# A change to a kernel

A Trainium2 kernel in Tile for eight cores. Each change is traced through the code before it is run; then its result is given, and at the end why.

## The kernel

This version passes the check below.

~~~python
import contextlib
from concourse import mybir
import concourse.bass as bass
from concourse.masks import make_identity, make_upper_triangular
G = [list(range(8))]
AF = mybir.ActivationFunctionType
ALU = mybir.AluOpType
BF = mybir.dt.bfloat16
F32 = mybir.dt.float32
F16 = mybir.dt.float16
I32 = mybir.dt.int32
NOSYNC = mybir.DependencyInfo(mybir.DependencyClass.NoSync, mybir.DependencyReason.DATA)
L, D, H, NE = 112, 512, 1024, 8
T = 375
NIMG = 257
TT = [(0, 128), (128, 128), (256, 119)]
SHIFT = 1024.0
MARK = 4096.0
CAP = 32
MAIN = 8 * CAP
OVS = [32, 64, 128]
WX = ["q", "k_img", "k", "v_img", "v"]
def input_shard_spec():
    s = ("core_a", "core_b", "hbm")
    spec = {"x": (s, None, None), "ctx_2048": (s, None, None)}
    for n, d in (("W1", 3), ("b1", 2), ("W2", 3), ("b2", 2), ("W3", 3)):
        spec["L0_ffn_" + n] = (s,) + (None,) * (d - 1)
    for n in WX:
        spec["L0_xattn_%s_w" % n] = (s, None)
    return spec
def kernel(tc, ins, outs):
    nc = tc.nc
    A = {k[len("L0_xattn_"):]: v for k, v in ins.items() if k.startswith("L0_xattn_")}
    Fp = {k[len("L0_ffn_"):]: v for k, v in ins.items() if k.startswith("L0_ffn_")}
    with tc.sbuf_pool(name="sb", bufs=1) as sb, tc.sbuf_pool(name="wk", bufs=3) as wk, \
            tc.psum_pool(name="ps", bufs=8) as pp:
        wt = {nm: sb.tile([128, 8, 4, 64], BF, name="wt_" + nm) for nm in WX[:3]}
        wtv = sb.tile([128, 8, 2, 4, 64], BF, name="wtv")
        xg = [sb.tile([L, 8, 256], BF, name="xg%d" % i) for i in range(2)]
        mall = sb.tile([L, 8, NE], BF, name="mall")
        mallr = sb.tile([L, 8, NE], BF, name="mallr")
        goty = [sb.tile([128, D], BF, name="goty%d" % k) for k in range(2)]
        goto = sb.tile([128, OVS[-1] // 16, D], BF, name="goto")
        res = [sb.tile([L, 8, 256], BF, name="res%d" % i) for i in range(2)]
        lands = [wt[nm][:] for nm in WX[:3]] + [wtv[:], mall[:], mallr[:], goto[:]] \
            + [t[:] for p in (xg, res, goty) for t in p]
        with tc.collective(replica_groups=G, shared_outs=lands, sems=15) as cc:
            body(nc, tc, cc, ins, outs, A, Fp, sb, wk, pp, wt, wtv, xg, mall, mallr, goty, goto, res)
def body(nc, tc, cc, ins, outs, A, Fp, sb, wk, pp, wt, wtv, xg, mall, mallr, goty, goto, res):
    sems = list(cc.sems)
    gota = [wt[nm][0:L].rearrange("p r c o -> p r (c o)") for nm in ("q", "k_img")]
    xgr = res
    def bank(dt=F32):
        return pp.tile([128, 512 if dt == F32 else 1024], dt, name="bank", tag="bank")
    def send(dst, src, sem, **kw):
        return cc.remote_dma_broadcast_einops(dst, src, remote_sem=sem, **kw)
    AG = dict(repeat="R p f -> S p R f")
    A2A = dict(rearrange="R p S f -> S p R f")
    nc.scalar.preload_act_table_set("natural_log_exp_and_others")
    own = sb.tile([128, 3, D], BF, name="own")
    xb = sb.tile([L + 1, D], BF, name="xb")
    x = xb[0:L]
    ctx = sb.tile([128, 3, D], BF, name="ctx")
    cd = ins["ctx_2048"][0]
    def load_own(q, i):
        q.dma_start(out=own[64 * (i % 2):64 * (i % 2) + 64, i // 2, :], in_=A[WX[i] + "_w"][:, :])
    load_own(nc.sync, 0)
    load_own(nc.scalar, 1)
    nc.sync.dma_start(out=x, in_=ins["x"][0])
    load_own(nc.scalar, 2)
    nc.scalar.dma_start(out=ctx[:, 0:2, :], in_=cd[0:256].rearrange("(a p) c -> p a c", p=128))
    nc.sync.dma_start(out=ctx[0:119, 2, :], in_=cd[256:375])
    qrow = sb.tile([4, 128], BF, name="qrow")
    groups = [[("kib", A["k_img_b"], 4), ("nki", A["norm_k_img_w"], 4), ("nq", A["norm_q_w"], 4),
               ("kb", A["k_b"], 4), ("nk", A["norm_k_w"], 4)],
              [("vb", A["v_b"], 4), ("vib", A["v_img_b"], 4), ("ob", A["o_b"], 4),
               ("b1", Fp["b1"][0], 8), ("b2", Fp["b2"][0], 8)]]
    ident = sb.tile([128, 128], BF, name="ident")
    make_identity(nc, ident[:])
    iot = sb.tile([L, 128], F16, name="iot")
    pick = sb.tile([4, 4, L], BF, name="pick")
    nc.gpsimd.memset(pick[:], 1.0)
    nc.gpsimd.affine_select(out=pick[:], in_=pick[:], compare_op=ALU.is_equal, fill=0.0, base=0,
                            pattern=[[-1, 4], [0, L]], channel_multiplier=1)
    early = nc.gpsimd.iota(iot[:], [[1, 128]], base=-int(SHIFT), channel_multiplier=0,
                           allow_small_or_imprecise_dtypes=True)
    rows, R = [], {}
    with tc.issue_after(early.ins):
        nc.gpsimd.dma_start(out=qrow[:], in_=A["q_b"].rearrange("(a p) -> a p", p=128))
    for g, items in enumerate(groups):
        t = sb.tile([sum(n for _, _, n in items), 128], BF, name="rows%d" % g)
        r0 = 0
        for i, (nm, ap, n) in enumerate(items):
            with tc.issue_after(early.ins):
                (nc.sync if g or i > 2 else nc.gpsimd).dma_start(out=t[r0:r0 + n, :], in_=ap.rearrange("(a p) -> a p", p=128))
            R[nm] = (g, r0)
            r0 += n
        rows.append(t)
        if g == 0:
            load_own(nc.sync, 3)
            load_own(nc.sync, 4)
    wo = sb.tile([128, 4, D], BF, name="wo")
    nc.sync.dma_start(out=wo[:], in_=A["o_w"].rearrange("(a p) c -> p a c", p=128))
    wg = sb.tile([128, 4, NE], BF, name="wg")
    nc.sync.dma_start(out=wg[:], in_=Fp["Wg"].rearrange("(a p) n -> p a n", p=128))
    nc.sync.dma_start(out=xb[L:L + 1, :], in_=A["o_b"].rearrange("(a p) -> a p", a=1))
    bgrow = sb.tile([1, NE], BF, name="bgrow")
    nc.sync.dma_start(out=bgrow[:], in_=Fp["bg"].rearrange("(a p) -> a p", a=1))
    b3 = sb.tile([NE, D], BF, name="b3")
    nc.sync.dma_start(out=b3[:], in_=Fp["b3"][:, :])
    ones = sb.tile([128, 512], BF, name="ones")
    nc.vector.memset(ones[:], 1.0)
    inv512 = sb.tile([128, 128], BF, name="inv512")
    nc.vector.memset(inv512[:], 1.0 / 512)
    inv16 = sb.tile([128, 1], BF, name="inv16")
    nc.vector.memset(inv16[:], 1.0 / 16)
    epsq = sb.tile([128, 1], F32, name="epsq")
    nc.vector.memset(epsq[:], 1e-6)
    epsk = sb.tile([128, 1], F32, name="epsk")
    nc.vector.memset(epsk[:], 32e-6)
    epsl = sb.tile([128, 1], F32, name="epsl")
    nc.vector.memset(epsl[:], 1e-5)
    def fill(n, after=None):
        warm = bank()
        with tc.issue_after(after.ins) if after is not None else contextlib.nullcontext():
            for _ in range(n):
                last = nc.tensor.matmul(warm[:], ones[:, 0:128], ones[:], start=True, stop=True)
        return last
    fill(5)
    def rsqrt(out, in_, eps, n):
        t = wk.tile([128, L], F32, name="lnv")
        tt = t[0:n, 0:in_.shape[1]]
        nc.scalar.activation(tt, in_, AF.Ln, bias=eps[0:n])
        nc.scalar.activation(out, tt, AF.Exp, scale=-0.5)
    U = sb.tile([128, 128], BF, name="U")
    make_upper_triangular(nc, U[:], 1.0, diag=False)
    na = len(OVS) + 2
    thr = sb.tile([1, na - 1], F32, name="thr")
    for k, n in enumerate(OVS + [896]):
        nc.vector.memset(thr[:, k:k + 1], float(n))
    def layernorm(xin, xout):
        st = wk.tile([L, 6], F32, name="bnst")
        mv = wk.tile([L, 2], F32, name="bnmv")
        nc.vector.bn_stats(st[:], xin)
        nc.vector.bn_aggr(mv[:], st[:])
        rs = wk.tile([L, 1], F32, name="bnrs")
        with tc.issue_after(snt[1].ins):
            rsqrt(rs[:], mv[:, 1:2], epsl, L)
        nc.vector.tensor_scalar(xout, xin, mv[:, 0:1], rs[:], ALU.subtract, ALU.mult)
    snd = sb.tile([128, 6, 4, 64], BF, name="snd")
    snt = []
    incs = []
    def turn(i, after):
        r0 = 64 * (i % 2)
        pb = bank(BF)
        with tc.issue_after(after.ins) if after is not None else contextlib.nullcontext():
            for c in range(4):
                tr = nc.tensor.transpose(pb[:, c * 64:(c + 1) * 64], own[r0:r0 + 64, i // 2, c * 128:(c + 1) * 128],
                                         ident[r0:r0 + 64, r0:r0 + 64])
        snt.append((nc.scalar.copy if i in (0, 1, 3) else nc.vector.tensor_copy)(
            snd[:, i], pb[:, 0:256].rearrange("p (c o) -> p c o", c=4)))
        return tr
    def send_weights(i):
        t = wt[WX[i]] if i < 3 else wtv
        src = snd[:, i].rearrange("p c o -> p (c o)") if i < 3 else snd[:, 3:5].rearrange("p w c o -> p (w c o)")
        dst = t[:].rearrange("p r c o -> p r (c o)") if i < 3 else t[:].rearrange("p r w c o -> p r (w c o)")
        incs.append(send(dst, src, sems[i], **AG))
    tr = None
    for i in range(3):
        tr = fill(1, turn(i, tr))
        send_weights(i)
    def project(dst, nm, o, rhs, first=True, last=True):
        for c in range(4):
            for j in range(2):
                nc.tensor.matmul(dst[64 * j:64 * j + 64], wt[nm][:, 2 * o + j, c, :], rhs[:, c, :],
                                 start=(first and c == 0), stop=(last and c == 3))
    xn = sb.tile([L, D], BF, name="xn")
    layernorm(x, xn[:])
    pb = bank(BF)
    for c in range(4):
        nc.tensor.transpose(pb[:, c * 128:c * 128 + L], xn[:, c * 128:(c + 1) * 128], ident[0:L, 0:L])
    xnT = sb.tile([128, 4, L], BF, name="xnT")
    nc.vector.tensor_copy(xnT[:], pb[:, 0:512].rearrange("p (c l) -> p c l", c=4)[:, :, 0:L])
    ctxT = sb.tile([128, 4, 384], BF, name="ctxT")
    for i, (t0, n) in enumerate(TT):
        pb = bank(BF)
        for c in range(4):
            nc.tensor.transpose(pb[:, c * 128:c * 128 + n], ctx[0:n, i, c * 128:(c + 1) * 128], ident[0:n, 0:n])
        nc.vector.tensor_copy(ctxT[:, :, t0:t0 + n], pb[:, 0:512].rearrange("p (c l) -> p c l", c=4)[:, :, 0:n])
    pb = bank(BF)
    for c in range(4):
        tr = nc.tensor.transpose(pb[:, c * 128:c * 128 + L], x[:, c * 128:(c + 1) * 128], ident[0:L, 0:L])
    for i in (3, 4):
        tr = turn(i, tr)
    send_weights(3)
    for i, t in enumerate([wt[nm] for nm in WX[:3]] + [wtv]):
        cc.wait_inc(sems[i], incs[i], acquire=[t[:]])
    weights_sent = cc.last_trigger
    fill(2, tr)
    ctxT2 = sb.tile([128, 4, 119], BF, name="ctxT2")
    nc.gpsimd.memset(ctxT2[:, :, 0:1], 0.0)
    nc.gpsimd.tensor_copy(ctxT2[:, :, 1:119], ctxT[:, :, 257:375])
    xT = sb.tile([128, 4, L], BF, name="xT")
    nc.scalar.copy(xT[:], pb[:, 0:512].rearrange("p (c l) -> p c l", c=4)[:, :, 0:L])
    w1 = sb.tile([128, 4, H], BF, name="w1")
    w2 = sb.tile([128, 8, H], BF, name="w2")
    w3 = sb.tile([128, 8, D], BF, name="w3")
    with tc.issue_after(weights_sent.ins):
        nc.gpsimd.dma_start(out=w1[:], in_=Fp["W1"][0].rearrange("(a p) c -> p a c", p=128))
        nc.gpsimd.dma_start(out=w2[:], in_=Fp["W2"][0].rearrange("(a p) c -> p a c", p=128))
        w3d = nc.gpsimd.dma_start(out=w3[:], in_=Fp["W3"][0].rearrange("(a p) c -> p a c", p=128))
    identb = sb.tile([L + 1, L], BF, name="identb")
    with tc.issue_after(w3d.ins):
        nc.gpsimd.memset(identb[:], 1.0)
        nc.gpsimd.affine_select(out=identb[:], in_=identb[:], compare_op=ALU.is_equal, fill=0.0, base=0,
                                pattern=[[-1, L]], channel_multiplier=1)
        nc.gpsimd.affine_select(out=identb[:], in_=identb[:], compare_op=ALU.is_gt, fill=1.0, base=L,
                                pattern=[[0, L]], channel_multiplier=-1)
    cols = [None, None]
    def make_cols(g):
        n = rows[g].shape[0]
        pb = bank(BF)
        nc.tensor.transpose(pb[:, 0:n], rows[g][:], ident[0:n, 0:n])
        cols[g] = sb.tile([128, n], F32, name="cols%d" % g)
        nc.vector.tensor_copy(cols[g][:], pb[:, 0:n])
        return pb
    def col(nm, o, n=1):
        g, r = R[nm]
        return cols[g][:, r + o:r + o + n]
    pq = bank()
    nc.tensor.matmul(pq[:, 0:4 * L], qrow[:], pick[:].rearrange("k o l -> k (o l)"), start=True, stop=False)
    for o in range(4):
        project(pq[:, o * L:(o + 1) * L], "q", o, xnT, first=False, last=(o == 3))
    make_cols(0)
    kbn = sb.tile([128, 4], F32, name="kbn")
    nc.vector.tensor_tensor(kbn[:], col("kib", 0, 4), col("nki", 0, 4), ALU.mult)
    sqq = sb.tile([128, 4, L], BF, name="sqq")
    nc.scalar.activation(sqq[:], pq[:, 0:4 * L], AF.Square)
    kT = sb.tile([128, 4, 384], BF, name="kT")
    sqk = sb.tile([128, 4, 384], BF, name="sqk")
    nc.gpsimd.memset(sqk[:, :, T:384], 1.0)
    pks = [bank() for _ in range(4)]
    rk = sb.tile([128, 3], F32, name="rk")
    PT = sb.tile([128, 3, 4, 4, L], BF, name="PT")
    def finish_q():
        pss = bank()
        for o in range(4):
            nc.tensor.matmul(pss[:, 0:L], inv512[:], sqq[:, o, :], start=(o == 0), stop=(o == 3))
        rq = sb.tile([128, L], F32, name="rq")
        rsqrt(rq[:], pss[:, 0:L], epsq, 128)
        for o in range(4):
            nc.vector.scalar_tensor_tensor(qT[:, o, :], pq[:, o * L:(o + 1) * L], col("nq", o), rq[:], ALU.mult, ALU.mult)
    qT = sb.tile([128, 4, L], BF, name="qT")
    def project_k(nm, bn, nn, a, b, inner=None):
        for o in range(4):
            pk = pks[o]
            project(pk[:, a:b], nm, o, ctxT[:, :, a:b])
            if o == 0 and inner is not None:
                inner()
            if a == 0:
                nc.scalar.activation(sqk[:, o, a:b], pk[:, a:b], AF.Square, bias=col(bn, o))
                if o % 2:
                    nc.scalar.activation(kT[:, o, a:b], pk[:, a:b], AF.Identity, scale=col(nn, o), bias=kbn[:, o:o + 1])
                else:
                    done = nc.vector.tensor_scalar(kT[:, o, a:b], pk[:, a:b], col(bn, o), col(nn, o), ALU.add, ALU.mult)
            else:
                kb = wk.tile([128, T - NIMG], F32, name="kb")
                nc.vector.tensor_scalar(kb[:], pk[:, a:b], col(bn, o), None, ALU.add)
                done = nc.vector.tensor_scalar(kT[:, o, a:b], kb[:], col(nn, o), None, ALU.mult)
                nc.gpsimd.tensor_tensor(sqk[:, o, a:b], kb[:], kb[:], ALU.mult)
        return done
    def key_scale(i0, i1):
        psk = bank()
        for i in range(i0, i1):
            for o in range(4):
                nc.tensor.matmul(psk[:, i:i + 1], sqk[:, o, i * 128:(i + 1) * 128], inv16[:], start=(o == 0), stop=(o == 3))
        rsqrt(rk[:, i0:i1], psk[:, i0:i1], epsk, 128)
    def scores(i):
        t0, n = TT[i]
        bk = [bank() for _ in range(4)]
        for o in range(4):
            for j in range(4):
                nc.tensor.matmul(bk[j][0:n, o * L:(o + 1) * L], kT[32 * j:32 * j + 32, o, t0:t0 + n],
                                 qT[32 * j:32 * j + 32, o, :], start=True, stop=True)
        for j in range(4):
            nc.scalar.activation(PT[0:n, i, j], bk[j][0:n, 0:4 * L], AF.Exp, scale=rk[0:n, i:i + 1])
    project_k("k_img", "kib", "nki", 0, NIMG, finish_q)
    key_scale(0, 2)
    scores(0)
    k_done = project_k("k", "kb", "nk", NIMG, T)
    key_scale(2, 3)
    scores(1)
    below = sb.tile([L, 8, 8], F16, name="below")
    nc.gpsimd.iota(below[:], [[-1, 8], [1, 8]], base=0, channel_multiplier=0, allow_small_or_imprecise_dtypes=True)
    lower = sb.tile([L, 1, 8], F32, name="lower")
    with tc.issue_after(k_done.ins):
        pid = nc.vector.partition_id()
        nc.vector.tensor_scalar(lower[:], below[:, bass.ds(pid, 1), :], 0.0, None, ALU.is_lt)
    pb = make_cols(1)
    obc = sb.tile([128, 4], BF, name="obc")
    nc.vector.tensor_copy(obc[:], pb[:, R["ob"][1]:R["ob"][1] + 4])
    vsum = sb.tile([128, 4], F32, name="vsum")
    nc.vector.tensor_tensor(vsum[:], col("vb", 0, 4), col("vib", 0, 4), ALU.add)
    V = sb.tile([128, 2, 16, 33], BF, name="V")
    nc.gpsimd.memset(V[:, :, :, 32:33], 1.0)
    V2 = sb.tile([128, 16, 66], BF, name="V2")
    nc.gpsimd.memset(V2[:, :, 32:33], 1.0)
    nc.gpsimd.memset(V2[:, :, 33:66], 0.0)
    nc.gpsimd.memset(V2[0:1, :, 65:66], 1.0)
    nc.gpsimd.memset(V2[0:1, :, 32:33], 0.0)
    for i in range(2):
        pv = bank()
        for c in range(4):
            nc.tensor.matmul(pv[:], ctxT[:, c, i * 128:(i + 1) * 128], wtv[:, :, 0, c, :],
                             start=(c == 0), stop=(c == 3))
        nc.vector.tensor_copy(V[:, i, :, 0:32], pv[:].rearrange("p (h d) -> p h d", d=32))
    scores(2)
    pv = bank()
    for c in range(4):
        nc.tensor.matmul(pv[0:1, :], ctxT[:, c, 256:257], wtv[:, :, 0, c, :], start=(c == 0), stop=(c == 3))
    nc.vector.tensor_copy(V2[0:1, :, 33:65], pv[0:1, :].rearrange("p (h d) -> p h d", d=32))
    pv = bank()
    for c in range(4):
        nc.tensor.matmul(pv[0:119, :], ctxT2[:, c, :], wtv[:, :, 1, c, :], start=(c == 0), stop=(c == 3))
    nc.vector.tensor_copy(V2[0:119, :, 0:32], pv[0:119, :].rearrange("p (h d) -> p h d", d=32))
    wto = sb.tile([128, 4, D], BF, name="wto")
    for hf in range(2):
        pb = bank(BF)
        for c in range(2):
            for o in range(4):
                k = hf * 2 + c
                nc.tensor.transpose(pb[:, c * 512 + o * 128:c * 512 + (o + 1) * 128], wo[:, o, k * 128:(k + 1) * 128],
                                    ident[:])
        nc.scalar.copy(wto[:, hf * 2:hf * 2 + 2, :], pb[:])
    def gate_base(pr):
        for c in range(4):
            nc.tensor.matmul(pr[0:L, 0:NE], xT[:, c, :], wg[:, c, :], start=(c == 0), stop=False)
            last = nc.tensor.matmul(pr[0:L, 0:NE], obc[:, c:c + 1].broadcast_to([128, L]), wg[:, c, :], start=False, stop=False)
        return last
    def residual(po):
        for hf in range(2):
            cs = slice(hf * 256, hf * 256 + 256)
            nc.tensor.matmul(po[hf][0:L, 0:256], identb[:], xb[:, cs], start=True, stop=False)
    attnT = sb.tile([128, 2, L], BF, name="attnT")
    attnT2 = sb.tile([128, 2, L], BF, name="attnT2")
    rz = sb.tile([L, 4, 8], F32, name="rz")
    bad = sb.tile([L, 1], F32, name="bad")
    x1 = sb.tile([L, D], F32, name="x1")
    xn2 = [sb.tile([L, 256], BF, name="xn2%d" % i) for i in range(2)]
    msk = sb.tile([L, NE], BF, name="msk")
    comb = sb.tile([L, NE], BF, name="comb")
    combT = sb.tile([NE, L], BF, name="combT")
    ats = []
    for o in range(4):
        pa = bank()
        for j in range(4):
            h = 4 * o + j
            c0 = j * 66
            nc.tensor.matmul(pa[0:L, c0:c0 + 66], PT[0:119, 2, j, o, :], V2[0:119, h, :], start=True, stop=False)
            for i in range(2):
                pvl = nc.tensor.matmul(pa[0:L, c0 + 33:c0 + 66], PT[:, i, j, o, :], V[:, i, h, :],
                                       start=False, stop=(i == 1))
        if o < 3:
            fill(1, pvl)
        pav = pa[0:L, 0:264].rearrange("p (g d) -> p g d", d=33)
        with tc.issue_after(norm.ins) if o else contextlib.nullcontext():
            nc.vector.reciprocal(rz[:, o, :], pav[:, :, 32])
        at = wk.tile([L, 2, 4, 32], BF, name="at", bufs=4)
        norm = nc.vector.tensor_tensor(at[:].rearrange("p k j d -> p j k d"),
                                pav[:, :, 0:32].rearrange("p (j k) d -> p j k d", k=2),
                                rz[:, o, :].rearrange("p (j k) -> p j k", k=2).unsqueeze(3).broadcast_to([L, 4, 2, 32]),
                                ALU.mult)
        ats.append(at)
    po = [bank() for _ in range(2)]
    with tc.issue_after(pvl.ins):
        residual(po)
    pg = bank()
    with tc.issue_after(pvl.ins):
        for c in range(4):
            for o in range(4):
                nc.tensor.matmul(pg[:, c * NE:(c + 1) * NE], wo[:, o, c * 128:(c + 1) * 128], wg[:, o, :],
                                 start=(o == 0), stop=(o == 3))
        for c in range(4):
            nc.tensor.matmul(pg[0:L, 32:40], ones[:, 0:L], wg[:, c, :], start=(c == 0), stop=(c == 3))
        nc.tensor.matmul(pg[0:L, 40:48], ones[0:1, 0:L], bgrow[:], start=True, stop=True)
    whl = sb.tile([128, 2, 4 * NE], BF, name="whl")
    csbg = sb.tile([L, 16], F32, name="csbg")
    with tc.issue_after(norm.ins):
        nc.vector.tensor_copy(whl[:, 0, :], pg[:, 0:32])
        nc.vector.tensor_tensor(whl[:, 1, :], pg[:, 0:32], whl[:, 0, :], ALU.subtract)
        nc.vector.tensor_scalar(csbg[:, 0:8], pg[0:L, 32:40], -1.0, None, ALU.mult)
        nc.vector.tensor_copy(csbg[:, 8:16], pg[0:L, 40:48])
    def after_attention(po, bad, mall, xg, sm):
        pbs = [bank() for _ in range(2)]
        for o in range(4):
            pb = pbs[o // 2]
            for k in range(2):
                tr = nc.tensor.matmul(pb[:, (o % 2) * 128:(o % 2) * 128 + L], ats[o][:, k].rearrange("p j d -> p (j d)"),
                                 ident[0:L, 0:L], start=(k == 0), stop=(k == 1))
        for o in range(2):
            nc.scalar.activation(attnT[:, o, :], pbs[0][:, o * 128:o * 128 + L], AF.Identity, bias=vsum[:, o:o + 1])
        nc.vector.tensor_tensor(attnT2[:], pbs[1][:, 0:256].rearrange("p (o l) -> p o l", o=2)[:, :, 0:L],
                                vsum[:, 2:4].unsqueeze(2).broadcast_to([128, 2, L]), ALU.add)
        pr = bank()
        with tc.issue_after(tr.ins):
            tr = gate_base(pr)
        def aT(c):
            return attnT[:, c, :] if c < 2 else attnT2[:, c - 2, :]
        st = wk.tile([L, 2, 6], F32, name="bnst2")
        for hf in range(2):
            cs = slice(hf * 256, hf * 256 + 256)
            with tc.issue_after(tr.ins):
                for c in range(4):
                    last = nc.tensor.matmul(po[hf][0:L, 0:256], aT(c), wto[:, c, cs], start=False, stop=(c == 3))
            nc.vector.bn_stats(st[:, hf, :], po[hf][0:L, 0:256])
        with tc.issue_after(last.ins):
            for c in range(4):
                for k in range(2):
                    last = nc.tensor.matmul(pr[0:L, 0:NE], aT(c), whl[:, k, c * NE:(c + 1) * NE], start=False,
                                            stop=(c == 3 and k == 1))
        fill(7, last)
        mv = wk.tile([L, 2], F32, name="bnmv")
        nc.vector.bn_aggr(mv[:], st[:].rearrange("p a b -> p (a b)"))
        rs = wk.tile([L, 1], F32, name="bnrs")
        rsqrt(rs[:], mv[:, 1:2], epsl, L)
        lg = wk.tile([L, NE], F32, name="lg")
        nc.vector.scalar_tensor_tensor(lg[:], csbg[:, 0:8], mv[:, 0:1], pr[0:L, 0:NE], ALU.mult, ALU.add)
        nmr = wk.tile([L, 1], F32, name="nmr")
        nm = nc.vector.scalar_tensor_tensor(nmr[:], mv[:, 0:1], -1.0, rs[:], ALU.mult, ALU.mult)
        with tc.issue_after(nm.ins):
            nc.vector.scalar_tensor_tensor(lg[:], lg[:], rs[:], csbg[:, 8:16], ALU.mult, ALU.add)
        mx = wk.tile([L, 8], F32, name="mx")
        nc.vector.max(mx[:], lg[:])
        ms = nc.vector.tensor_scalar(msk[:], lg[:], mx[:, 1:2], bad[:] if bad is not None else None, ALU.is_ge,
                                *([ALU.add] if bad is not None else []))
        nc.scalar.activation(xn2[0][:], po[0][0:L, 0:256], AF.Identity, scale=rs[:], bias=nmr[:])
        with tc.issue_after(ms.ins):
            nc.vector.tensor_scalar(xn2[1][:], po[1][0:L, 0:256], mv[:, 0:1], rs[:], ALU.subtract, ALU.mult)
        inc = [send(mall[:], msk[:], sems[sm], **AG)]
        inc += [send(xg[i][:], xn2[i][:], sems[sm + 1 + i], **AG) for i in range(2)]
        for hf in range(2):
            nc.scalar.copy(x1[:, hf * 256:hf * 256 + 256], po[hf][0:L, 0:256])
        cc.wait_inc(sems[sm], inc[0], acquire=[mall[:]])
        for i in range(2):
            cc.wait_inc(sems[sm + 1 + i], inc[1 + i], acquire=[xg[i][:]])
        return lg, mx
    def gate_weights(lg, mx, after):
        nmx = wk.tile([L, 1], F32, name="nmx")
        nc.vector.tensor_scalar(nmx[:], mx[:, 0:1], -1.0, None, ALU.mult)
        eg = wk.tile([L, NE], F32, name="eg")
        zg = wk.tile([L, 1], F32, name="zg")
        gexp = nc.scalar.activation(eg[:], lg[:], AF.Exp, bias=nmx[:], accum_out=zg[:])
        gl = nc.scalar.preload_act_table_set("gelu_and_others")
        tc.add_manual_dep(gl.ins, gexp.ins.name, NOSYNC, reason="table order")
        with tc.issue_after(after.ins) if after is not None else contextlib.nullcontext():
            rzg = wk.tile([L, 1], F32, name="rzg")
            nc.vector.reciprocal(rzg[:], zg[:])
            mk = wk.tile([L, NE], F32, name="mk")
            nc.vector.tensor_scalar(mk[:], lg[:], mx[:, 1:2], rzg[:], ALU.is_ge, ALU.mult)
            nc.vector.tensor_tensor(comb[:], mk[:], eg[:], ALU.mult)
    ok = wk.tile([L, 32], F32, name="ok")
    rzf = rz[:].rearrange("p o g -> p (o g)")
    nc.vector.tensor_scalar(ok[:], rzf, 1e-30, None, ALU.is_gt)
    nc.vector.scalar_tensor_tensor(ok[:], rzf, 1e20, ok[:], ALU.is_lt, ALU.mult)
    nc.vector.tensor_reduce(bad[:], ok[:], mybir.AxisListType.X, ALU.min)
    nc.vector.tensor_scalar(bad[:], bad[:], 0.5, MARK, ALU.is_lt, ALU.mult)
    lg, mx = after_attention(po, bad, mall, xg, 4)
    pn = bank()
    mallf = mall[:].rearrange("p s e -> p (s e)")
    nc.tensor.matmul(pn[0:L, 64:128], ones[0:L, 0:L], mallf, start=True, stop=True)
    rk_mm = nc.tensor.matmul(pn[0:L, 0:64], U[0:L, 0:L], mallf, start=True, stop=True)
    fill(3, rk_mm)
    rank = pn[0:L, 0:64].rearrange("p (s e) -> p s e", s=8)
    ov = sb.tile([L, 8, NE], F32, name="ov")
    nc.vector.tensor_scalar(ov[:], pn[0:L, 64:128].rearrange("p (s e) -> p s e", s=8), float(CAP), 0.0,
                            ALU.subtract, ALU.max)
    me = bass.ds(pid, 1)
    m = mall[:, :, me]
    rm = sb.tile([L, 8, 1], F32, name="rm")
    nc.vector.scalar_tensor_tensor(rm[:], m, -SHIFT, rank[:, :, me], ALU.mult, ALU.add)
    tot = sb.tile([1, NE], F32, name="tot")
    nc.vector.tensor_reduce(tot[:], ov[0:1].rearrange("p s e -> p e s"), mybir.AxisListType.X, ALU.add)
    mxt = sb.tile([1, 8], F32, name="mxt")
    nc.vector.max(mxt[:], tot[:])
    ge = sb.tile([1, na - 1], F32, name="ge")
    seli = sb.tile([1, 1], I32, name="seli")
    with nc.allow_low_precision("small integers"):
        nc.vector.tensor_scalar(ge[:], thr[:], mxt[:, 0:1], 0.0, ALU.is_lt, ALU.add, accum_out=seli[:])
    S = sb.tile([L, 2, 8, 16], BF, name="S")
    nc.vector.tensor_tensor(S[:], iot[:, 0:32].rearrange("p (k j) -> p k j", k=2).unsqueeze(2).broadcast_to([L, 2, 8, 16]),
                            rm[:, :, 0].unsqueeze(1).unsqueeze(3).broadcast_to([L, 2, 8, 16]), ALU.is_equal)
    part = sb.tile([L, 2, 8, 256], BF, name="part")
    xs = sb.tile([128, 4, 448], BF, name="xs")
    def xgc(xg, s, c):
        return xg[c // 2][:, s, (c % 2) * 128:(c % 2) * 128 + 128]
    def overflow_slot(out, rank, member, offset, n):
        mo = wk.tile([L, n], F32, name="mo")
        nc.vector.scalar_tensor_tensor(mo[:], rank, CAP - SHIFT, member, ALU.is_ge, ALU.mult)
        nc.vector.tensor_scalar(mo[:], mo[:], -4.0 * SHIFT, 4.0 * SHIFT - CAP, ALU.mult, ALU.add)
        nc.vector.tensor_tensor(out, rank, offset, ALU.add)
        nc.vector.tensor_tensor(out, out, mo[:], ALU.add)
    of = sb.tile([L, 9], F32, name="of")
    nc.vector.memset(of[:, 0:1], 0.0)
    nc.vector.tensor_tensor_scan(of[:, 1:9], ov[:, :, me][:, :, 0], ov[:, :, me][:, :, 0], 0.0, ALU.add, ALU.bypass)
    po2 = sb.tile([L, 8], F32, name="po2")
    overflow_slot(po2[:], rm[:, :, 0], m[:, :, 0], of[:, 0:8], 8)
    def overflow_matrix(OV):
        So = wk.tile([L, 8, 128], BF, name="So", bufs=1)
        so = nc.vector.tensor_tensor(So[:, :, 0:OV], iot[:, 0:OV].unsqueeze(1).broadcast_to([L, 8, OV]),
                                po2[:].unsqueeze(2).broadcast_to([L, 8, OV]), ALU.is_equal)
        return So, so
    So, so = overflow_matrix(OVS[0])
    gate_weights(lg, mx, so)
    N0 = MAIN + OVS[0]
    for c0 in range(0, 4, 2):
        ps = [bank() for _ in range(2)]
        with tc.issue_after(gat.ins) if c0 else contextlib.nullcontext():
            for c in range(2):
                pk = ps[c][:, 0:MAIN].rearrange("p (k s j) -> p k s j", k=2, s=8)
                for s in range(8):
                    gat = nc.tensor.matmul(pk[:, :, s, :], xgc(xg, s, c0 + c), S[:, :, s, :], start=True, stop=True)
        if c0 == 0:
            gat = fill(1, gat)
        with tc.issue_after(gat.ins):
            for c in range(2):
                for s in range(8):
                    gat = nc.tensor.matmul(ps[c][:, MAIN:N0], xgc(xg, s, c0 + c), So[:, s, 0:OVS[0]],
                                           start=(s == 0), stop=(s == 7))
                (nc.vector.tensor_copy if c % 2 else nc.scalar.copy)(xs[:, c0 + c, 0:N0], ps[c][:, 0:N0])
    h1 = sb.tile([128, 8, 448], BF, name="h1")
    PRE = 3
    ps = [bank() for _ in range(PRE)]
    for c0 in range(0, 4, 2):
        for o in range(PRE):
            with tc.issue_after(gat.ins):
                for c in range(c0, c0 + 2):
                    gat = nc.tensor.matmul(ps[o][:, 0:N0], w1[:, c, o * 128:(o + 1) * 128], xs[:, c, 0:N0],
                                           start=(c == 0), stop=(c == 3))
    for o in range(PRE):
        nc.scalar.activation(h1[:, o, 0:N0], ps[o][:, 0:N0], AF.Gelu, bias=col("b1", o))
    sel = nc.values_load(seli[0:1, 0:1], min_val=0, max_val=na - 1,
                         skip_runtime_bounds_check_because="a sum of na - 1 comparisons")
    def mlp(NS, between=None, later=None, done=0):
        for o in range(done, 8):
            p = bank()
            for c in range(4):
                nc.tensor.matmul(p[:, 0:NS], w1[:, c, o * 128:(o + 1) * 128], xs[:, c, 0:NS],
                                 start=(c == 0), stop=(c == 3))
            nc.scalar.activation(h1[:, o, 0:NS], p[:, 0:NS], AF.Gelu, bias=col("b1", o))
        if between is not None:
            between()
        h2 = wk.tile([128, 8, 448], BF, name="h2", bufs=1)
        for o in range(8):
            p = bank()
            for c in range(8):
                nc.tensor.matmul(p[:, 0:NS], w2[:, c, o * 128:(o + 1) * 128], h1[:, c, 0:NS],
                                 start=(c == 0), stop=(c == 7))
            nc.scalar.activation(h2[:, o, 0:NS], p[:, 0:NS], AF.Gelu, bias=col("b2", o))
            if o == 0 and later is not None:
                later()
        return h2
    def comb_rows():
        pb = bank(BF)
        nc.tensor.transpose(pb[0:NE, 0:L], comb[:], ident[0:L, 0:L])
        nc.vector.tensor_copy(combT[:], pb[0:NE, 0:L])
    def begin_sum():
        pf = [bank() for _ in range(2)]
        for i in range(2):
            nc.tensor.matmul(pf[i][0:L, 0:256], combT[:], b3[:, i * 256:(i + 1) * 256], start=True, stop=False)
        return pf
    fin = [sb.tile([L, 256], BF, name="fin%d" % i) for i in range(2)]
    od = outs[0].rearrange("b l d -> l b d")
    def finish_half(i, pf):
        nc.vector.tensor_tensor(fin[i][:], pf[0:L, 0:256], x1[:, i * 256:(i + 1) * 256], ALU.add)
        incr = send(res[i][:], fin[i][:], sems[9 + i], **AG)
        cc.wait_inc(sems[9 + i], incr, acquire=[res[i][:]])
        (nc.sync if i else nc.scalar).dma_start(out=od[:, :, i * 256:(i + 1) * 256], in_=res[i][:])
    def arm_fixed(OV):
        cc.rebase()
        NS, nk = MAIN + OV, OV // 16
        if OV != OVS[0]:
            So, _ = overflow_matrix(OV)
            p = bank()
            for c in range(4):
                for s in range(8):
                    nc.tensor.matmul(p[:, c * OV:(c + 1) * OV], xgc(xg, s, c), So[:, s, 0:OV],
                                     start=(s == 0), stop=(s == 7))
            nc.vector.tensor_copy(xs[:, :, MAIN:NS], p[:, 0:4 * OV].rearrange("p (c n) -> p c n", c=4))
        pn2 = bank()
        nc.tensor.matmul(pn2[0:L, 0:NE], U[0:L, 0:L], msk[:], start=True, stop=True)
        rmo = wk.tile([L, NE], F32, name="rmo")
        nc.vector.scalar_tensor_tensor(rmo[:], msk[:], -SHIFT, pn2[0:L, 0:NE], ALU.mult, ALU.add)
        Sw = wk.tile([L, 10, 8, 16], BF, name="Sw", bufs=1)
        def weighted(out, nk, pos):
            sh = [L, nk, 8, 16]
            nc.vector.tensor_tensor(
                out, iot[:, 0:nk * 16].rearrange("p (k j) -> p k j", k=nk).unsqueeze(2).broadcast_to(sh),
                pos.unsqueeze(1).unsqueeze(3).broadcast_to(sh), ALU.is_equal)
            nc.vector.tensor_tensor(out, out, comb[:].unsqueeze(1).unsqueeze(3).broadcast_to(sh), ALU.mult)
        weighted(Sw[:, 0:2], 2, rmo[:])
        lo = wk.tile([L, 8, NE], F32, name="lo")
        nc.vector.tensor_tensor(lo[:], ov[:], lower[:, 0, :].unsqueeze(2).broadcast_to([L, 8, NE]), ALU.mult)
        oo = wk.tile([L, NE], F32, name="oo")
        nc.vector.tensor_reduce(oo[:], lo[:].rearrange("p s e -> p e s"), mybir.AxisListType.X, ALU.add)
        poo = wk.tile([L, NE], F32, name="poo")
        overflow_slot(poo[:], rmo[:], msk[:], oo[:], NE)
        weighted(Sw[:, 2:2 + nk], nk, poo[:])
        ST = wk.tile([128, 10, L], BF, name="ST", bufs=1)
        pf = []
        def between():
            comb_rows()
            for k0 in range(0, 2 + nk, 8):
                n = min(8, 2 + nk - k0)
                pb = bank(BF)
                for k in range(n):
                    nc.tensor.transpose(pb[:, k * 128:k * 128 + L], Sw[:, k0 + k].rearrange("p e j -> p (e j)"),
                                        ident[0:L, 0:L])
                nc.vector.tensor_copy(ST[:, k0:k0 + n], pb[:, 0:n * 128].rearrange("p (k l) -> p k l", k=n)[:, :, 0:L])
        h2 = mlp(NS, between, lambda: pf.extend(begin_sum()), PRE if OV == OVS[0] else 0)
        kd = 2 if nk == 2 else 1
        groups = [(kk, d) for kk in range(nk) for d in range(kd)]
        yo = part[0:16].rearrange("p h s f -> p (h s f)").rearrange("p (k f) -> p k f", f=D)
        for k0 in range(0, len(groups), 4):
            ps = [bank() for _ in range(2)]
            for c in range(8 // kd):
                for g in range(4):
                    kk, d = groups[k0 + g]
                    a = MAIN + kk * 16
                    c_ = c + d * (8 // kd)
                    nc.tensor.matmul(ps[g // 2][32 * g:32 * g + 16, :], h2[:, c_, a:a + 16], w3[:, c_, :],
                                     start=(c == 0), stop=(c == 8 // kd - 1))
            for g in range(4):
                (nc.scalar.copy if g // 2 else nc.vector.tensor_copy)(yo[:, k0 + g, :], ps[g // 2][32 * g:32 * g + 16, :])
        ng = len(groups)
        inco = send(goto[:, 0:ng, :], yo[:, 0:ng, :], sems[7], repeat="R p k f -> S (R p) k f")
        incy = []
        for i in range(2):
            y = wk.tile([128, 2, 256], BF, name="y%d" % i, bufs=1)
            cs = slice(i * 256, i * 256 + 256)
            for k in range(2):
                p = bank()
                for c in range(8):
                    nc.tensor.matmul(p[:, 0:256], h2[:, c, k * 128:(k + 1) * 128], w3[:, c, cs], start=(c == 0), stop=(c == 7))
                (nc.scalar.copy if k else nc.vector.tensor_copy)(y[:, k, :], p[:, 0:256])
            incy.append(send(goty[i][:].rearrange("p (k f) -> p k f", k=2), y[:], sems[8 + 6 * i],
                             rearrange="R (S p) k f -> S (R p) k f"))
        cc.wait_inc(sems[7], inco, acquire=[goto[:, 0:ng, :]])
        for i in range(2):
            for k in range(ng):
                nc.tensor.matmul(pf[i][0:L, 0:256], ST[:, 2 + groups[k][0], :], goto[:, k, i * 256:(i + 1) * 256],
                                 start=False, stop=False)
            cc.wait_inc(sems[8 + 6 * i], incy[i], acquire=[goty[i][:]])
            for k in range(2):
                nc.tensor.matmul(pf[i][0:L, 0:256], ST[:, k, :], goty[i][:, k * 256:(k + 1) * 256],
                                 start=False, stop=(k == 1))
            finish_half(i, pf[i])
    def arm_any(mall, xg):
        pn = bank()
        mallf = mall[:].rearrange("p s e -> p (s e)")
        nc.tensor.matmul(pn[0:L, 64:128], ones[0:L, 0:L], mallf, start=True, stop=True)
        nc.tensor.matmul(pn[0:L, 0:64], U[0:L, 0:L], mallf, start=True, stop=True)
        nall = wk.tile([L, 8, 1], F32, name="nall", bufs=1)
        nc.vector.tensor_copy(nall[:], pn[0:L, 64:128].rearrange("p (s e) -> p s e", s=8)[:, :, me])
        pos = wk.tile([L, 8, 1], F32, name="pos", bufs=1)
        nc.vector.scalar_tensor_tensor(pos[:], mall[:, :, me], -SHIFT,
                                       pn[0:L, 0:64].rearrange("p (s e) -> p s e", s=8)[:, :, me], ALU.mult, ALU.add)
        offs = wk.tile([L, 9], F32, name="offs", bufs=1)
        nc.vector.memset(offs[:, 0:1], 0.0)
        nc.vector.tensor_tensor_scan(offs[:, 1:9], nall[:, :, 0], nall[:, :, 0], 0.0, ALU.add, ALU.bypass)
        nc.vector.tensor_tensor(pos[:, :, 0], pos[:, :, 0], offs[:, 0:8], ALU.add)
        NS = 448
        for r in range(2):
            iob = wk.tile([L, NS], F16, name="iob", bufs=1)
            nc.gpsimd.iota(iob[:], [[1, NS]], base=r * NS - int(SHIFT), channel_multiplier=0,
                           allow_small_or_imprecise_dtypes=True)
            Sb = wk.tile([L, 8, NS], BF, name="Sb", bufs=1)
            for s in range(8):
                nc.vector.tensor_scalar(Sb[:, s, :], iob[:], pos[:, s, :], None, ALU.is_equal)
            for c in range(4):
                p = bank()
                for s in range(8):
                    nc.tensor.matmul(p[:, 0:NS], xgc(xg, s, c), Sb[:, s, :], start=(s == 0), stop=(s == 7))
                nc.vector.tensor_copy(xs[:, c, 0:NS], p[:, 0:NS])
            h2 = mlp(NS)
            yb = wk.tile([128, 4, D], BF, name="yb", bufs=1)
            for k in range(4):
                mm = min(128, NS - k * 128)
                p = bank()
                for c in range(8):
                    nc.tensor.matmul(p[0:mm, :], h2[:, c, k * 128:k * 128 + mm], w3[:, c, :], start=(c == 0), stop=(c == 7))
                nc.scalar.copy(yb[0:mm, k, :], p[0:mm, :])
            for s in range(8):
                pb = bank(BF)
                for k in range(4):
                    mm = min(128, NS - k * 128)
                    nc.tensor.transpose(pb[0:mm, k * 128:k * 128 + L], Sb[:, s, k * 128:k * 128 + mm], ident[0:L, 0:L])
                STb = wk.tile([128, 4, L], BF, name="STb", bufs=2)
                nc.vector.tensor_copy(STb[0:64], pb[0:64, 0:512].rearrange("p (k l) -> p k l", k=4)[:, :, 0:L])
                nc.vector.tensor_copy(STb[64:128, 0:3], pb[64:128, 0:384].rearrange("p (k l) -> p k l", k=3)[:, :, 0:L])
                p = bank()
                for k in range(4):
                    mm = min(128, NS - k * 128)
                    nc.tensor.matmul(p[0:L, :], STb[0:mm, k, :], yb[0:mm, k, :], start=(k == 0), stop=(k == 3))
                for hf in range(2):
                    pc = p[0:L, hf * 256:hf * 256 + 256]
                    if r == 0:
                        nc.vector.tensor_copy(part[:, hf, s, :], pc)
                    else:
                        nc.vector.tensor_tensor(part[:, hf, s, :], pc, part[:, hf, s, :], ALU.add)
        inc = [send(gota[i], part[:, i], sems[7 + i], **A2A) for i in range(2)]
        comb_rows()
        pf = begin_sum()
        diag = wk.tile([L, L], BF, name="diag", bufs=2)
        for i in range(2):
            cc.wait_inc(sems[7 + i], inc[i], acquire=[gota[i]])
        cf = wk.tile([L, NE], F32, name="cf", bufs=1)
        nc.vector.tensor_copy(cf[:], comb[:])
        for e in range(8):
            diag = wk.tile([L, L], BF, name="diag", bufs=2)
            nc.vector.tensor_scalar(diag[:], ident[0:L, 0:L], cf[:, e:e + 1], None, ALU.mult)
            for i in range(2):
                nc.tensor.matmul(pf[i][0:L, 0:256], diag[:], gota[i][:, e, :], start=False, stop=(e == 7))
        for i in range(2):
            finish_half(i, pf[i])
    def attention_true_max():
        rkb = wk.tile([128, 384], F32, name="rkb", bufs=1)
        pk = bank()
        for o in range(4):
            nc.tensor.matmul(pk[:, 0:384], inv16[:].broadcast_to([128, 128]), sqk[:, o, :], start=(o == 0), stop=(o == 3))
        nc.scalar.activation(rkb[:], pk[:, 0:384], AF.Ln, bias=epsk[:])
        nc.scalar.activation(rkb[:], rkb[:], AF.Exp, scale=-0.5)
        kn = wk.tile([128, 4, 384], BF, name="kn", bufs=1)
        for o in range(4):
            nc.vector.tensor_tensor(kn[:, o, 0:T], kT[:, o, 0:T], rkb[:, 0:T], ALU.mult)
        for o in range(4):
            for j in range(4):
                h = 4 * o + j
                p = bank()
                nc.tensor.matmul(p[0:L, 0:T], qT[32 * j:32 * j + 32, o, :], kn[32 * j:32 * j + 32, o, 0:T],
                                 start=True, stop=True)
                P = wk.tile([L, 384], BF, name="P", bufs=2)
                for a, b in ((0, NIMG), (NIMG, T)):
                    hm = wk.tile([L, 1], F32, name="hm")
                    nc.vector.tensor_reduce(hm[:], p[0:L, a:b], mybir.AxisListType.X, ALU.max, negate=True)
                    hz = wk.tile([L, 1], F32, name="hz")
                    nc.scalar.activation(P[:, a:b], p[0:L, a:b], AF.Exp, bias=hm[:], accum_out=hz[:])
                    nc.vector.reciprocal(hz[:], hz[:])
                    nc.vector.tensor_scalar(P[:, a:b], P[:, a:b], hz[:], None, ALU.mult)
                pb = bank(BF)
                for i, (t0, n) in enumerate(TT):
                    nc.tensor.transpose(pb[0:n, i * 128:i * 128 + L], P[:, t0:t0 + n], ident[0:L, 0:L])
                Pt = wk.tile([128, 3, L], BF, name="Pt", bufs=2)
                for i, (t0, n) in enumerate(TT):
                    nc.vector.tensor_copy(Pt[0:n, i, :], pb[0:n, i * 128:i * 128 + L])
                p = bank()
                for i in range(2):
                    nc.tensor.matmul(p[0:L, 0:32], Pt[:, i, :], V[:, i, h, 0:32], start=(i == 0), stop=False)
                nc.tensor.matmul(p[0:L, 0:32], Pt[0:119, 2, :], V2[0:119, h, 33:65], start=False, stop=True)
                nc.tensor.matmul(p[0:L, 32:64], Pt[0:119, 2, :], V2[0:119, h, 0:32], start=True, stop=True)
                nc.vector.tensor_copy(ats[o][:, :, j, :], p[0:L, 0:64].rearrange("p (k d) -> p k d", k=2))
    for arm in tc.Switch(sel, na):
        if arm < len(OVS):
            arm_fixed(OVS[arm])
        elif arm == len(OVS):
            arm_any(mall, xg)
        else:
            attention_true_max()
            po = [bank() for _ in range(2)]
            residual(po)
            gate_weights(*after_attention(po, None, mallr, xgr, 11), None)
            arm_any(mallr, xgr)
~~~

## The check

Each version is built for the chip and then run in the instruction-level simulator with its race detector on. The run must end, and the outputs must be finite and agree with the reference within bounds. A version can fail by a data race, a semaphore race, a deadlock, NaN or inf, wrong values, a read of memory that it has not written, or a refusal by the build. The simulator fills memory that was never written with NaN and refuses most reads of bytes that still belong to an earlier tile. Tile gives a tile its slot at its first write; tiles of one tag take their slots in the order in which the code first writes them, while other ready work may be reordered; a deadlock over slots is found when the kernel is built. The race detector takes semaphore waits and drains, with what follows from them, as order. Queue order serves between TensorE's matmuls and transposes, except in the row-tile case below; on another engine it does not order a compute instruction's write after an earlier compute instruction's read, whatever the distance. It also counts as data races, when nothing orders them, two engines on one PSUM bank and 32-partition quadrant, reads included; two matmuls from different row tiles of one tiling mode into one bank and quadrant; and two Pool instructions in which different Q7 cores both read or both write the same 16 partitions, the cores being counted from each operand's start partition. A wait on an engine's compute instruction covers its earlier compute instructions. Most reads of SBUF or PSUM bytes last written under another tensor's name are refused, padding included.

## Change 1, to the kernel above

~~~diff
--- before.py
+++ after.py
@@ -69,10 +69,14 @@
     nc.sync.dma_start(out=x, in_=ins["x"][0])
     load_own(nc.scalar, 2)
     nc.scalar.dma_start(out=ctx[:, 0:2, :], in_=cd[0:256].rearrange("(a p) c -> p a c", p=128))
+    load_own(nc.scalar, 3)
+    rows = [sb.tile([n, 128], BF, name="rows%d" % g) for g, n in enumerate((12, 8, 28))]
+    nc.sync.dma_start(out=rows[0][0:4, :], in_=A["norm_q_w"].rearrange("(a p) -> a p", p=128))
     nc.sync.dma_start(out=ctx[0:119, 2, :], in_=cd[256:375])
+    load_own(nc.sync, 4)
     qrow = sb.tile([4, 128], BF, name="qrow")
-    groups = [[("kib", A["k_img_b"], 4), ("nki", A["norm_k_img_w"], 4), ("nq", A["norm_q_w"], 4),
-               ("kb", A["k_b"], 4), ("nk", A["norm_k_w"], 4)],
+    groups = [[("nq", None, 4), ("kib", A["k_img_b"], 4), ("nki", A["norm_k_img_w"], 4)],
+              [("kb", A["k_b"], 4), ("nk", A["norm_k_w"], 4)],
               [("vb", A["v_b"], 4), ("vib", A["v_img_b"], 4), ("ob", A["o_b"], 4),
                ("b1", Fp["b1"][0], 8), ("b2", Fp["b2"][0], 8)]]
     ident = sb.tile([128, 128], BF, name="ident")
@@ -84,23 +88,18 @@
                             pattern=[[-1, 4], [0, L]], channel_multiplier=1)
     early = nc.gpsimd.iota(iot[:], [[1, 128]], base=-int(SHIFT), channel_multiplier=0,
                            allow_small_or_imprecise_dtypes=True)
-    rows, R = [], {}
+    R = {}
     with tc.issue_after(early.ins):
         nc.gpsimd.dma_start(out=qrow[:], in_=A["q_b"].rearrange("(a p) -> a p", p=128))
     for g, items in enumerate(groups):
-        t = sb.tile([sum(n for _, _, n in items), 128], BF, name="rows%d" % g)
         r0 = 0
-        for i, (nm, ap, n) in enumerate(items):
-            with tc.issue_after(early.ins):
-                (nc.sync if g or i > 2 else nc.gpsimd).dma_start(out=t[r0:r0 + n, :], in_=ap.rearrange("(a p) -> a p", p=128))
+        for nm, ap, n in items:
+            if ap is not None:
+                with tc.issue_after(early.ins):
+                    (nc.sync if g else nc.gpsimd).dma_start(out=rows[g][r0:r0 + n, :],
+                                                            in_=ap.rearrange("(a p) -> a p", p=128))
             R[nm] = (g, r0)
             r0 += n
-        rows.append(t)
-        if g == 0:
-            load_own(nc.sync, 3)
-            load_own(nc.sync, 4)
-    wo = sb.tile([128, 4, D], BF, name="wo")
-    nc.sync.dma_start(out=wo[:], in_=A["o_w"].rearrange("(a p) c -> p a c", p=128))
     wg = sb.tile([128, 4, NE], BF, name="wg")
     nc.sync.dma_start(out=wg[:], in_=Fp["Wg"].rearrange("(a p) n -> p a n", p=128))
     nc.sync.dma_start(out=xb[L:L + 1, :], in_=A["o_b"].rearrange("(a p) -> a p", a=1))
@@ -172,8 +171,9 @@
     def project(dst, nm, o, rhs, first=True, last=True):
         for c in range(4):
             for j in range(2):
-                nc.tensor.matmul(dst[64 * j:64 * j + 64], wt[nm][:, 2 * o + j, c, :], rhs[:, c, :],
-                                 start=(first and c == 0), stop=(last and c == 3))
+                mm = nc.tensor.matmul(dst[64 * j:64 * j + 64], wt[nm][:, 2 * o + j, c, :], rhs[:, c, :],
+                                      start=(first and c == 0), stop=(last and c == 3))
+        return mm
     xn = sb.tile([L, D], BF, name="xn")
     layernorm(x, xn[:])
     pb = bank(BF)
@@ -190,33 +190,14 @@
     pb = bank(BF)
     for c in range(4):
         tr = nc.tensor.transpose(pb[:, c * 128:c * 128 + L], x[:, c * 128:(c + 1) * 128], ident[0:L, 0:L])
-    for i in (3, 4):
-        tr = turn(i, tr)
-    send_weights(3)
-    for i, t in enumerate([wt[nm] for nm in WX[:3]] + [wtv]):
-        cc.wait_inc(sems[i], incs[i], acquire=[t[:]])
-    weights_sent = cc.last_trigger
+    tr = turn(3, tr)
     fill(2, tr)
     ctxT2 = sb.tile([128, 4, 119], BF, name="ctxT2")
     nc.gpsimd.memset(ctxT2[:, :, 0:1], 0.0)
     nc.gpsimd.tensor_copy(ctxT2[:, :, 1:119], ctxT[:, :, 257:375])
     xT = sb.tile([128, 4, L], BF, name="xT")
     nc.scalar.copy(xT[:], pb[:, 0:512].rearrange("p (c l) -> p c l", c=4)[:, :, 0:L])
-    w1 = sb.tile([128, 4, H], BF, name="w1")
-    w2 = sb.tile([128, 8, H], BF, name="w2")
-    w3 = sb.tile([128, 8, D], BF, name="w3")
-    with tc.issue_after(weights_sent.ins):
-        nc.gpsimd.dma_start(out=w1[:], in_=Fp["W1"][0].rearrange("(a p) c -> p a c", p=128))
-        nc.gpsimd.dma_start(out=w2[:], in_=Fp["W2"][0].rearrange("(a p) c -> p a c", p=128))
-        w3d = nc.gpsimd.dma_start(out=w3[:], in_=Fp["W3"][0].rearrange("(a p) c -> p a c", p=128))
-    identb = sb.tile([L + 1, L], BF, name="identb")
-    with tc.issue_after(w3d.ins):
-        nc.gpsimd.memset(identb[:], 1.0)
-        nc.gpsimd.affine_select(out=identb[:], in_=identb[:], compare_op=ALU.is_equal, fill=0.0, base=0,
-                                pattern=[[-1, L]], channel_multiplier=1)
-        nc.gpsimd.affine_select(out=identb[:], in_=identb[:], compare_op=ALU.is_gt, fill=1.0, base=L,
-                                pattern=[[0, L]], channel_multiplier=-1)
-    cols = [None, None]
+    cols = [None, None, None]
     def make_cols(g):
         n = rows[g].shape[0]
         pb = bank(BF)
@@ -228,10 +209,32 @@
         g, r = R[nm]
         return cols[g][:, r + o:r + o + n]
     pq = bank()
-    nc.tensor.matmul(pq[:, 0:4 * L], qrow[:], pick[:].rearrange("k o l -> k (o l)"), start=True, stop=False)
+    qmm = nc.tensor.matmul(pq[:, 0:4 * L], qrow[:], pick[:].rearrange("k o l -> k (o l)"), start=True, stop=False)
     for o in range(4):
-        project(pq[:, o * L:(o + 1) * L], "q", o, xnT, first=False, last=(o == 3))
-    make_cols(0)
+        qmm = project(pq[:, o * L:(o + 1) * L], "q", o, xnT, first=False, last=(o == 3))
+    tr = turn(4, qmm)
+    send_weights(3)
+    for i, t in enumerate([wt[nm] for nm in WX[:3]] + [wtv]):
+        cc.wait_inc(sems[i], incs[i], acquire=[t[:]])
+    weights_sent = cc.last_trigger
+    w1 = sb.tile([128, 4, H], BF, name="w1")
+    w2 = sb.tile([128, 8, H], BF, name="w2")
+    w3 = sb.tile([128, 8, D], BF, name="w3")
+    wo = sb.tile([128, 4, D], BF, name="wo")
+    with tc.issue_after(weights_sent.ins):
+        nc.gpsimd.dma_start(out=wo[:], in_=A["o_w"].rearrange("(a p) c -> p a c", p=128))
+        nc.gpsimd.dma_start(out=w1[:], in_=Fp["W1"][0].rearrange("(a p) c -> p a c", p=128))
+        nc.gpsimd.dma_start(out=w2[:], in_=Fp["W2"][0].rearrange("(a p) c -> p a c", p=128))
+        w3d = nc.gpsimd.dma_start(out=w3[:], in_=Fp["W3"][0].rearrange("(a p) c -> p a c", p=128))
+    identb = sb.tile([L + 1, L], BF, name="identb")
+    with tc.issue_after(w3d.ins):
+        nc.gpsimd.memset(identb[:], 1.0)
+        nc.gpsimd.affine_select(out=identb[:], in_=identb[:], compare_op=ALU.is_equal, fill=0.0, base=0,
+                                pattern=[[-1, L]], channel_multiplier=1)
+        nc.gpsimd.affine_select(out=identb[:], in_=identb[:], compare_op=ALU.is_gt, fill=1.0, base=L,
+                                pattern=[[0, L]], channel_multiplier=-1)
+    with tc.issue_after(tr.ins):
+        make_cols(0)
     kbn = sb.tile([128, 4], F32, name="kbn")
     nc.vector.tensor_tensor(kbn[:], col("kib", 0, 4), col("nki", 0, 4), ALU.mult)
     sqq = sb.tile([128, 4, L], BF, name="sqq")
@@ -287,6 +290,7 @@
     project_k("k_img", "kib", "nki", 0, NIMG, finish_q)
     key_scale(0, 2)
     scores(0)
+    make_cols(1)
     k_done = project_k("k", "kb", "nk", NIMG, T)
     key_scale(2, 3)
     scores(1)
@@ -296,7 +300,7 @@
     with tc.issue_after(k_done.ins):
         pid = nc.vector.partition_id()
         nc.vector.tensor_scalar(lower[:], below[:, bass.ds(pid, 1), :], 0.0, None, ALU.is_lt)
-    pb = make_cols(1)
+    pb = make_cols(2)
     obc = sb.tile([128, 4], BF, name="obc")
     nc.vector.tensor_copy(obc[:], pb[:, R["ob"][1]:R["ob"][1] + 4])
     vsum = sb.tile([128, 4], F32, name="vsum")
~~~

### Trace

1. The hunks in order.
 - Loads: `load_own(nc.scalar, 3)` and `load_own(nc.sync, 4)` move up. `rows` becomes three tiles of 12, 8 and 28 partitions, and `norm_q_w` goes into `rows[0][0:4]`.
 - Groups: three lists instead of two. `nq` has `None` as its source and sits at offset 0.
 - Row loop: skips `None`, and the queue is Pool for g=0, SP otherwise. The `wo` load leaves this place.
 - `project` returns its last matmul.
 - The block of `turn(3)`, `turn(4)`, `send_weights(3)`, the four `cc.wait_inc` calls, and the `w1`/`w2`/`w3`/`identb` code is removed here; only `turn(3, tr)` stays. `cols` gets three entries.
 - After the q projection come `turn(4, qmm)`, `send_weights(3)`, the four waits, the weight loads with `wo` on Pool, `identb`, and `make_cols(0)`.
 - `make_cols(1)` goes after `scores(0)`, and `make_cols(2)` replaces the later `make_cols(1)`.

2. Rows and columns. Group 0 is nq, kib, nki at offsets 0, 4, 8, which is 12 rows. Group 1 is kb, nk at 0, 4, which is 8. Group 2 is vb 0, vib 4, ob 8, b1 12, b2 20, which is 28. The sizes match `(12, 8, 28)`. Who writes `rows[0][0:4]`, now that `ap` is `None`? The new `nc.sync.dma_start(out=rows[0][0:4, :], ...)` does, from `norm_q_w`. Every row has a writer before its transpose, so nothing is stale here.

3. Are the columns made before they are read? `finish_q` reads `col("nq")`, and `project_k("k_img")` reads kib and nki; `make_cols(0)` is written before both. `project_k("k")` reads kb and nk, after `make_cols(1)`. `obc` takes `pb` from `make_cols(2)` at `R["ob"][1]` = 8, and that `pb` holds group 2. `vsum`, b1 and b2 come from `cols[2]`. Consistent.

4. Banks. Do the added allocations form a cycle over eight slots? Written order: the x transpose bank, turn 3, `fill(2)`, `pq`, turn 4, `make_cols(0)`, four `pks`, `pss`, `psk`, four score banks, `make_cols(1)`. The four `pks` stay alive until `project_k("k")`. With the four score banks that makes eight; `make_cols(1)` needs one of them back. The score banks are freed by the `AF.Exp` activations, which need `rk`, and `rk` needs only `psk` and `sqk`. None of these depends on `cols[1]`, so the slot comes free. `pq` is freed by `finish_q`, which runs inside the first `project_k`. No cycle.

5. `snd` and `snt`. `send_weights(3)` reads `snd[:, 3:5]`. Slice 3 is written by `turn(3)` on ScalarE, slice 4 by `turn(4)` on VectorE, and both precede the send in the code. `layernorm` uses `snt[1]`, which exists by then. Both `own` halves for 3 and 4 are loaded earlier than before: `own[64:128, 1]` and `own[0:64, 2]`, disjoint from the others.

6. `wo`. The load now follows `weights_sent` on Pool. Its readers are the `wto` transposes and the `pg` matmuls, both written later. `identb` is read by `residual`, later as well. The order by tile dependency holds, and only timing moves.

7. The removed block takes waits with it. Which readers of `wt` stood behind them? `wt["q"]`, `wt["k_img"]`, `wt["k"]` and `wtv` are landing buffers: `lands = [wt[nm][:] for nm in WX[:3]] + [wtv[:], ...]`. Their bytes come from eight cores through `send(dst, src, sems[i], **AG)`, and the receiver learns of them by `cc.wait_inc(sems[i], incs[i], acquire=[t[:]])`. Before the change, all four waits preceded the line `project(pq[:, o * L:(o + 1) * L], "q", ...)`. After it, the code order is:
 `qmm = nc.tensor.matmul(pq[:, 0:4 * L], qrow[:], pick...)`,
 `qmm = project(..., "q", o, xnT, ...)` for o = 0..3,
 `tr = turn(4, qmm)`, `send_weights(3)`, and only then `cc.wait_inc(sems[0], incs[0], acquire=[wt["q"][:]])`.

8. First trip by hand: o=0, c=0, j=0 reads `wt["q"][:, 0, 0, :]`, the 64 columns from core 0; j=1 reads `[:, 1, 0, :]`, from core 1. Middle trip: o=2 reads slots 4 and 5. Last trip: o=3, c=3, j=1 reads slot 7. So all eight cores' slices are read, 32 matmuls in all, without any wait on `sems[0]` in front of them.

9. Does something else order these reads? The matmuls need `qrow`, `pick` and `xnT`. `xnT` comes from `x`, `ident` and the layer norm, all local. `issue_after(snt[1].ins)` orders only against the local copy of weight 1. The local `send` of weight 0 could at most order the reads after this core's own sending; it says nothing about the writes of seven other cores. The Trainium skill on DMA says the full completion increment is what tells that data has landed. That increment is now waited on after the matmuls.

10. Can the reorder of ready work save it? The acquire counts as a later access of `wt["q"]`, so a dependency tracker would put it behind the reads, not before them. `turn(4, qmm)` also holds on TensorE until `qmm`, and `send_weights(3)` needs `turn(4)`. The wait on `sems[0]` itself needs neither, so no hang follows; the read merely goes early.

11. What is in `wt["q"]` when it is read? Nothing else writes this tile: `gota` aliases it only in `arm_any`, much later. The landing moves 512 KiB into each core, after own load, transpose, copy and send. `xnT` needs an x load, the layer norm and four transposes, though the ctx transposes, `turn(3)` and two fill matmuls also precede on TensorE in code order. The passing code put fill matmuls before the q projection, which fits TensorE waiting there for the weights. The read most likely comes before all slices have landed, so it meets bytes never written. If on some core the bytes are there already, the read is still unordered with the remote write, which is a data race.

12. k_img, k and wtv readers: `project_k` and the `pv` matmuls come after the moved waits, so they are covered.

13. Weighing. The q projection reads a landing buffer ahead of its acquire, on every core and every schedule. Steps 2 to 6 show no other fault. The forecast is a read of unwritten memory at the first q matmuls, with a data race on the same bytes as the near alternative, depending on which of arrival and read is first.

Verdict before the run: it reads memory that it has not written, or goes out of bounds (chance of passing: 6 in 100).

### Result

The version failed with a data race.

~~~text
concourse.bass_interp.WorkerRaceCondition: Worker process crashed during simulation: 1 (exit code 1), 3 (exit code 1), 4 (exit code 1), 6 (exit code 1), 7 (exit code 1)
Worker 1 raised bass_rust.RaceCondition: Multi-core race on wt_q_103: prior op issued by core 0, current op issued by core 0 (detected on core 0)
READ(wt_q_103) without proper synchronization with prior op WRITE(wt_q_103) that updates collective_0_88 to 8, but this READ only waited on collective_0_88 >= 0.
Prior Instruction I-200 :  PL RemoteDMABroadcastHostgenTriggerAnt wait:S[monotonic_255]>=R[Pool_monotonic_255_cnt] out=[dt.bfloat16@wt_q_103_set:[[2048, 128], [1, 2048]]] in=[dt.bfloat16@snd_191_set:[[1536, 128], [1, 256]]] contiguous_bytes=512 remote_sem=101 remote_sem_name=collective_0_88 local_sem_update=SyncUpdate(sync_type='semaphore', id=137, ant_name='DMAHOSTGEN1_88', update_mode='sem-add-imm', update_value=16, update_reg=None) src_stride_d=0 src_stride_i=262144 src_stride_j=0 dst_stride_s=512 dst_stride_i=262144 dst_stride_j=0 dim_i=128 dim_j=1 dst_shared=False cce=0 cce_dtype=0 replic [cut]
Current Instruction I-4668 :  PE Ldweights wait:S[DMAHOSTGEN0_88]>=16 in=[dt.bfloat16@wt_q_103_set:[[2048, 128], [1, 64]]] tile_size=(128, 64) tile_position=(0, 0)  layer=timed_kernel
Prior Instruction Traceback:
File "kernel.py", line 48, in kernel
body(nc, tc, cc, ins, outs, A, Fp, sb, wk, pp, wt, wtv, xg, mall, mallr, goty, goto, res)
File "kernel.py", line 170, in body
send_weights(i)
File "kernel.py", line 166, in send_weights
incs.append(send(dst, src, sems[i], **AG))
File "kernel.py", line 56, in send
return cc.remote_dma_broadcast_einops(dst, src, remote_sem=sem, **kw)
~~~

## Trying a fix

Steps 7 to 9 found this: the message's READ of `wt_q_103` is a q-projection load that waited on `collective_0_88 >= 0`, the WRITE being `send_weights(0)`. A repair must declare weight 0's wait before `project`, and can keep `turn(4, qmm)` and `send_weights(3)` late.

~~~diff
--- before.py
+++ after.py
@@ -192,4 +192,6 @@
         tr = nc.tensor.transpose(pb[:, c * 128:c * 128 + L], x[:, c * 128:(c + 1) * 128], ident[0:L, 0:L])
     tr = turn(3, tr)
+    for i in range(3):
+        cc.wait_inc(sems[i], incs[i], acquire=[wt[WX[i]][:]])
     fill(2, tr)
     ctxT2 = sb.tile([128, 4, 119], BF, name="ctxT2")
@@ -215,6 +217,5 @@
     tr = turn(4, qmm)
     send_weights(3)
-    for i, t in enumerate([wt[nm] for nm in WX[:3]] + [wtv]):
-        cc.wait_inc(sems[i], incs[i], acquire=[t[:]])
+    cc.wait_inc(sems[3], incs[3], acquire=[wtv[:]])
     weights_sent = cc.last_trigger
     w1 = sb.tile([128, 4, H], BF, name="w1")
~~~

All reads of `wt` now follow their acquires, and `wtv` is acquired after its send and before the `pv` matmuls. The early declarations hold no engine, so the fourth send still goes out after the q projection. That projection needs only the first send of each core, so no cycle across cores arises. The remaining risk is a second fault hidden by the early stop, in the moved loads, the added `make_cols` bank or the later Pool work; the trace finds none. Chance of passing: 88 in 100.

The patched version was refused by the build.

~~~text
(TensorScalarPtr: I-821)Source Kernel "test_kernel:timed_kernel"File "kernel.py",line 493 [INTERNAL_ERROR] [NCC_IXCG995] DveReadAccumulator output must be a floating-point type, but it is Dtype::int32 - Please open a support ticket at https:/issues/new. You may also be able to obtain more information using the 'XLA_IR_DEBUG' and 'XLA_HLO_DEBUG' environment variables.
~~~

### A second try, on top of the first

The run gives no verdict on the race: the build refused the version before simulation, so the first cause is neither refuted nor shown cured. The new message names an accumulator output of `Dtype::int32` on a `TensorScalarPtr`, line 493. Of the printed `accum_out` operands, `zg` and `hz` are F32 tiles; `seli`, written by the `tensor_scalar` over `thr`, is the only I32 one. Neither change 1 nor the first patch touches that line, and why the unchanged kernel passed with it cannot be read from the code. The Trainium skill on DVE scalar operands and state states that accumulator reads reject int32. A repair can give the accumulator a floating-point tile and still hand `values_load` an integer: sum into F32, then copy to `seli`. The sum of four comparisons is an exact small integer.

~~~diff
--- before.py
+++ after.py
@@ -490,6 +490,8 @@
     ge = sb.tile([1, na - 1], F32, name="ge")
     seli = sb.tile([1, 1], I32, name="seli")
+    self32 = sb.tile([1, 1], F32, name="self32")
     with nc.allow_low_precision("small integers"):
-        nc.vector.tensor_scalar(ge[:], thr[:], mxt[:, 0:1], 0.0, ALU.is_lt, ALU.add, accum_out=seli[:])
+        nc.vector.tensor_scalar(ge[:], thr[:], mxt[:, 0:1], 0.0, ALU.is_lt, ALU.add, accum_out=self32[:])
+        nc.vector.tensor_copy(seli[:], self32[:])
     S = sb.tile([L, 2, 8, 16], BF, name="S")
     nc.vector.tensor_tensor(S[:], iot[:, 0:32].rearrange("p (k j) -> p k j", k=2).unsqueeze(2).broadcast_to([L, 2, 8, 16]),
~~~

The accumulator output becomes floating point, which the refusal asks for, and `seli` receives the same integer from 0 to 4 through a converting copy, so `Switch` picks the same arm. Tile orders the sum before the copy and the copy before `values_load`. The new tile takes only four data bytes per partition before padding. The risks are another refusal behind this one and a simulator fault that the refused build never reached, since the moved waits have not yet been run. Chance of passing: 82 in 100.

The patched version passed the check.

The pass confirms both patches together on the race and the refusal; the first patch alone was refused before simulation, the second was never tried without the first, and the patched version was not run on a chip. The wait cures the race and adds no needless order, since only later uses of the three `wt` tiles are newly held. The change's late `turn(4, qmm)` and fourth send stay. The three declarations could also stand directly before `pq = bank()`. The extra copy costs one Vector instruction.

## Why change 1 failed

As called here, `cc.wait_inc` executes nothing, and of the reads and writes of its `acquire=` buffers it holds back only those that stand later in the code. In the passing kernel all four calls stood before the q projection, and that protected its reads of `wt["q"]`. In change 1 the call for `sems[0]` stands after the projection, so its reads do not wait for the count on `sems[0]`.

The second rule concerns the accumulator: its output must be a floating-point type, as the build's refusal says. The line with `accum_out=seli[:]` stands unchanged in the kernel that passed, and the printed lines do not show why it was refused only later.

A chip could be harmed by the missing wait too. Nothing printed orders the peers' pushes before these reads, and the Trainium skill on DMA says that only the full increment means all data has landed, so the q projection can use stale weights. No chip was run.

The trace in hindsight. Steps 7 to 9 found the cause, and step 8's first trip is the Ldweights in the message. Step 13 ranked the outcomes wrongly: "a read of unwritten memory at the first q matmuls, with a data race on the same bytes as the near alternative".

It leaned on step 11's "most likely comes before all slices have landed", a guess about timing that no printed line settles. What was certain is the missing order, which is a race even where the bytes have landed, as step 11 itself says. In the reported case the write is the prior operation, so those bytes were not unwritten.

Step 10 says of the wait: "The acquire counts as a later access". It executes nothing here and binds later uses of the buffer, not the reads before it.

The trace did not look at the accumulator line, which the change leaves alone. Its refusal came up only after the first patch, and the patched version passed with an F32 sum copied to `seli`.

To carry over. When a change moves `cc.wait_inc` or a reader of its landing buffer, check that every read of the landed data, and every write that must come after the landing, still follows the call in the code. If one does not and nothing else orders it after the landing, forecast a failure from the missing order: a data race, or, for a read that comes before the bytes have landed, a read of memory that the version has not written.
